# A change to a kernel

A Trainium2 kernel in raw Bass. Each change is traced through the code before it is run; then its result is given, and at the end why.

## The inputs

From the reference program:

~~~python
kernel_name = 'mk_adj_ffn_d1_adj_r2_6334aa'
_drawn_inputs = setup_inputs
def setup_inputs(seed: int=0):
    np.random.seed(seed)
    _w = jnp.asarray
    def _rec_inputs():
        import jax
        import jax.numpy as jnp
        _gk = jax.random.key(seed)
        x = -0.0002422 + 1 * jax.random.normal(jax.random.fold_in(_gk, 1), (32, 256, 512), jnp.float32)
        _w = (1.0 + jnp.arange(256, dtype=jnp.float32)) ** (-0.5)
        _w = _w / _w.mean()
        _pij = jnp.clip(0.03125 * _w[:, None] * _w[None, :], 0.0, 1.0)
        _a = jax.random.uniform(jax.random.fold_in(_gk, 2), (32, 256, 256)) < _pij
        adj = _a.astype(jnp.int32)
        return (x, adj)
    x, adj = _rec_inputs()
    def _L0_gnn_setup():
        import jax, jax.numpy as jnp
        import numpy as np
        IN_DIM = 512
        OUT_DIM = 512
        BATCH = 128
        NUM_OBJS = 100
        key = jax.random.key(seed)
        k1, k2, k3, k4, k5 = jax.random.split(key, 5)
        stdv = 1.0 / np.sqrt(OUT_DIM)
        feature = jax.random.normal(k1, (BATCH, NUM_OBJS, IN_DIM), dtype=jnp.float32)
        graph = jax.random.randint(k2, (BATCH, NUM_OBJS, NUM_OBJS), 0, 2, dtype=jnp.int32)
        weight = jax.random.uniform(k3, (IN_DIM, OUT_DIM), dtype=jnp.float32, minval=-stdv, maxval=stdv)
        wq = jax.random.uniform(k4, (IN_DIM, OUT_DIM), dtype=jnp.float32, minval=-stdv, maxval=stdv)
        wk = jax.random.uniform(k5, (IN_DIM, OUT_DIM), dtype=jnp.float32, minval=-stdv, maxval=stdv)
        return {'feature': feature, 'graph': graph, 'weight': weight, 'wq': wq, 'wk': wk}
    _L0_gnn_all = _L0_gnn_setup()
    _L0_gnn_in = {k: v for k, v in _L0_gnn_all.items() if k in ('weight', 'wq', 'wk')}
    del _L0_gnn_all
    def _L0_ffn_setup():
        import jax, jax.numpy as jnp
        import numpy as np
        CAPACITY_FACTOR = 0.5
        NUM_HEADS = 16
        key = jax.random.key(seed)
        ks = jax.random.split(key, 6)
        B, N, D = (4, 2048, 512)
        s = 1.0 / np.sqrt(D)
        return {'token_inputs': jax.random.normal(ks[0], (B, N, D), jnp.float32), 'Wg': jax.random.normal(ks[1], (D, 1), jnp.float32) * s, 'Wq': jax.random.normal(ks[2], (D, D), jnp.float32) * s, 'Wk': jax.random.normal(ks[3], (D, D), jnp.float32) * s, 'Wv': jax.random.normal(ks[4], (D, D), jnp.float32) * s, 'Wo': jax.random.normal(ks[5], (D, D), jnp.float32) * s}
    _L0_ffn_all = _L0_ffn_setup()
    _L0_ffn_in = {k: v for k, v in _L0_ffn_all.items() if k in ('Wg', 'Wq', 'Wk', 'Wv', 'Wo')}
    del _L0_ffn_all
    return {'x': x, 'adj': adj, 'L0_gnn_weight': _L0_gnn_in['weight'], 'L0_gnn_wq': _L0_gnn_in['wq'], 'L0_gnn_wk': _L0_gnn_in['wk'], 'L0_ffn_Wg': _L0_ffn_in['Wg'], 'L0_ffn_Wq': _L0_ffn_in['Wq'], 'L0_ffn_Wk': _L0_ffn_in['Wk'], 'L0_ffn_Wv': _L0_ffn_in['Wv'], 'L0_ffn_Wo': _L0_ffn_in['Wo']}
def setup_inputs(seed=0):
    import zlib
    import numpy as np
    out = dict(_drawn_inputs(seed))
    spreads = {}
    factors = {}
    for name, (base, spread) in spreads.items():
        noise = np.random.default_rng([zlib.crc32(name.encode()), seed]).standard_normal(out[name].shape)
        drawn = base * np.exp(spread * noise) if base else spread * noise
        out[name] = jnp.asarray(drawn.astype(out[name].dtype))
    for name, factor in factors.items():
        out[name] = (out[name] * factor).astype(out[name].dtype)
    return out
~~~

## The kernel

This version passes the check below. Parts that the changes do not touch are left out, as marked.

~~~python
import math
from contextlib import ExitStack
import concourse.bass as bass
from concourse import mybir
def gnn_then_routed_attention(nc, x, adj_t, gnn_w, gnn_wq_t, gnn_wk_t, gate_w, wq, wk, wv, wo, out):
    fp32, fp16, i32 = mybir.dt.float32, mybir.dt.float16, mybir.dt.int32
    ALU, ACT, AX = mybir.AluOpType, mybir.ActivationFunctionType, mybir.AxisListType
    BATCHES, TOKENS, DIM = x.shape
    P = 128
    TC = TOKENS // P
    KC = DIM // P
    PICKED = TOKENS // 2
    HEADS = 16
    DH = DIM // HEADS
    GROUPS = P // DH
    EPS = 1e-5
    TINY = 2.0 ** -126
    FOLD = 2.0 ** -15
    assert PICKED == P and TC == 2 and KC == 4 and GROUPS == KC
    ctx = ExitStack()
    with ctx:
        def sb(name, shape, dt=fp32):
            return ctx.enter_context(nc.sbuf_tensor(name, shape, dt))
        def sem(name):
            return ctx.enter_context(nc.semaphore(name))
        def pair(name, shape):
            return [sb(f"{name}_hi", shape, fp16), sb(f"{name}_lo", shape, fp16)]
        NW = 7
        W_SLOTS = 5
# ... lines 30 to 57 left out
        var_eps = [sb(f"var_eps{i}", [P, TC]) for i in range(2)]
        rstd = [sb(f"rstd{i}", [P, TC]) for i in range(2)]
        xn = sb("xn", [P, TC, DIM])
        xn_t = [pair(f"xn_t{i}", [P, KC, TOKENS]) for i in range(2)]
        xqk_t = pair("xqk_t", [P, KC, TOKENS])
        al_masked = sb("al_masked", [P, TC, TOKENS])
        al_relu = sb("al_relu", [P, TC, TOKENS])
        al_max = sb("al_max", [P, TC])
        al_bias = sb("al_bias", [P, TC])
        al_exp = sb("al_exp", [P, TC, TOKENS])
        al_sum = sb("al_sum", [P, TC])
        al_rec = sb("al_rec", [P, TC])
        alpha = pair("alpha", [P, TC, TOKENS])
        y = pair("y", [P, TC, DIM])
        xn2 = sb("xn2", [P, TC, DIM])
        xn2_s = pair("xn2_s", [P, TC, DIM])
        z_junk = sb("z_junk", [P, TC, DIM])
        z = sb("z", [P, TC])
        z_exp = sb("z_exp", [P, TC])
        z_den = sb("z_den", [P, TC])
        gate = sb("gate", [P, TC])
        gate_out = [sb(f"gate_out{i}", [P, TC]) for i in range(2)]
        cmp_junk = sb("cmp_junk", [P, TC, TOKENS], fp16)
        rank = sb("rank", [P, TC])
        pick = sb("pick", [P, TC, PICKED], fp16)
        pick_t = sb("pick_t", [P, TOKENS], fp16)
        sel_t = pair("sel_t", [P, KC, PICKED])
        q_t = pair("q_t", [P, KC, PICKED])
        k_t = pair("k_t", [P, KC, PICKED])
        v = sb("v", [P, HEADS, 2, DH], fp16)
        s_max = sb("s_max", [P, HEADS])
        s_bias = sb("s_bias", [P, HEADS])
        e = sb("e", [P, GROUPS, KC, PICKED])
        e_t = pair("e_t", [P, GROUPS, KC, PICKED])
        e_sum = sb("e_sum", [P, HEADS])
        o_rec = sb("o_rec", [P, HEADS])
        o_cross = sb("o_cross", [P, HEADS, DH])
        o_sum = sb("o_sum", [P, HEADS, DH])
        o_norm = sb("o_norm", [P, HEADS, DH])
        o_t = pair("o_t", [P, KC, PICKED])
        proj = pair("proj", [P, DIM])
        banks = [ctx.enter_context(nc.psum_tensor(f"bank{i}", [P, DIM], fp32)) for i in range(8)]
        S, B = banks[:4], banks[4:]
        ps_xqk = [S[0], S[1]]
        ps_ot = S[2]
        ps_z = S[2]
        ps_pick_t = S[2][:, 0:TOKENS // 2].bitcast(fp16)
        ps_proj = S[3]
        ps_alpha = S[3]
        ps_scores = S
        ps_et = S
        ps_out = [B[0], B[1]]
        ps_sel = [B[2], B[3]]
        ps_q, ps_k, ps_v = B[2], B[3], B[0]
        ps_y = [B[1], B[2]]
        ps_xt = [B[0], B[1]]
        ps_msg = [B[1], B[2]]
        ps_o = [B[3], B[0]]
        ps_bound = [B[2], B[2], S[2], B[2]]
        consts_zeroed = sem("consts_zeroed")
        consts_ready = sem("consts_ready")
        w_max_ready = sem("w_max_ready")
        w_top_psum = sem("w_top_psum")
        w_top_ready = sem("w_top_ready")
        w_diag_ready = sem("w_diag_ready")
        w_bound_psum = sem("w_bound_psum")
        w_bound_ready = sem("w_bound_ready")
        w_pow_ready = sem("w_pow_ready")
        w_rec_ready = sem("w_rec_ready")
        w_scale_ready = sem("w_scale_ready")
        w_hi_ready = sem("w_hi_ready")
        w_lo_ready = sem("w_lo_ready")
        w1_hi_ready = sem("w1_hi_ready")
        w_scaled_ready = sem("w_scaled_ready")
        w_scaled_by_pool = sem("w_scaled_by_pool")
        w_low_by_pool = sem("w_low_by_pool")
        qk_psum = sem("qk_psum")
        qk_hi_ready = sem("qk_hi_ready")
        qk_lo_ready = sem("qk_lo_ready")
        unscale_ready = sem("unscale_ready")
        stats1_ready = sem("stats1_ready")
        moments1_ready = sem("moments1_ready")
        var1_ready = sem("var1_ready")
        rstd1_ready = sem("rstd1_ready")
        xn_ready = sem("xn_ready")
        stats2_ready = sem("stats2_ready")
        moments2_ready = sem("moments2_ready")
        var2_ready = sem("var2_ready")
        rstd2_ready = sem("rstd2_ready")
        xn2_ready = sem("xn2_ready")
        xn2_hi_ready = sem("xn2_hi_ready")
# ... lines 149 to 169 left out
        z_ready = sem("z_ready")
# ... lines 171 to 187 left out
        k_lo_ready = sem("k_lo_ready")
        v_psum = sem("v_psum")
        v_hi_ready = sem("v_hi_ready")
        v_lo_ready = sem("v_lo_ready")
        scores_psum = sem("scores_psum")
# ... lines 193 to 203 left out
        ot_psum = sem("ot_psum")
        ot_hi_ready = sem("ot_hi_ready")
        ot_lo_ready = sem("ot_lo_ready")
        proj_psum = sem("proj_psum")
        proj_hi_ready = sem("proj_hi_ready")
# ... lines 209 to 216 left out
        WGROUPS = [(0, 2), (2, 3), (3, 6), (6, NW)]
# ... lines 218 to 220 left out
        def periods(engine, period):
            period(0, 0, 0, gnn=True, attn=False, tail=False, nxt=True)
            period(1, 0, 1, gnn=True, attn=True, tail=False, nxt=True)
            with engine.Fori(1, BATCHES // 2 - 1) as half:
                period(half * 2, half, 0, gnn=True, attn=True, tail=True, nxt=True)
                period(half * 2 + 1, half, 1, gnn=True, attn=True, tail=True, nxt=True)
            end = BATCHES // 2
            period(BATCHES - 2, end - 1, 0, gnn=True, attn=True, tail=True, nxt=True)
            period(BATCHES - 1, end - 1, 1, gnn=True, attn=True, tail=True, nxt=False)
            period(BATCHES, end, 0, gnn=False, attn=True, tail=True, nxt=False)
            period(BATCHES + 1, end, 1, gnn=False, attn=False, tail=True, nxt=False)
        def first(t):
            return isinstance(t, int) and t == 0
        def second(t):
            return isinstance(t, int) and t == 1
        def slot(half, par, back):
            return (par - back) % 2, half + (par - back) // 2
        block = ctx.enter_context(nc.Block())
        @block.sync
        def _(sp):
            def load_x(b, buf):
                sp.dma_start(x_in[buf][:, :, :], x_view[b]).then_inc(x_loaded[buf], 16)
            def load_adj(b, buf):
                sp.dma_start(adj_in[buf][:, :, :], adj_view[b]).then_inc(adj_loaded[buf], 16)
            def load_w(i, w):
                sp.dma_start(w_raw[:, i % W_SLOTS, :].rearrange("p (k n) -> p k n", k=KC),
                             w.rearrange("(k p) n -> p k n", p=P)).then_inc(w_loaded[i], 16)
# ... lines 248 to 255 left out
            for i, w in ((3, wq), (4, wk), (5, wv), (6, wo)):
                if i >= W_SLOTS:
                    sp.wait_ge(w_lo_ready, i - W_SLOTS + 1)
                load_w(i, w)
            def period(t, half, par, gnn, attn, tail, nxt):
                if nxt and attn:
                    sp.wait_ge(x_mid_ready, (t - 1) * TC + TC)
                    load_x(t + 1, slot(half, par, -1)[0])
                if tail:
                    sp.wait_ge(out_ready, (t - 2) * TC + TC)
                    buf = slot(half, par, 2)[0]
                    sp.dma_start(out_view[t - 2], x_mid[buf][:, :, :]).then_inc(out_stored[buf], 16)
                if gnn and not (isinstance(t, int) and t + 2 >= BATCHES):
                    sp.wait_ge(al_masked_ready, t + 1)
                    load_adj(t + 2, slot(half, par, -2)[0])
# ... lines 271 to 274 left out
        def _(pool):
# ... lines 276 to 290 left out
            def inverse_std(n, b, moments_ready, var_ready, rstd_ready):
                pool.wait_ge(moments_ready, b * TC + TC)
                pool.tensor_tensor(var_eps[n][:, :], moments[n][:, :, 1], eps[:, :], ALU.add)\
                    .then_inc(var_ready, 1)
                pool.wait_ge(var_ready, b + 1)
                pool.tensor_tensor(rstd[n][:, :], var_eps[n][:, :], half_neg[:, :], ALU.pow)\
                    .then_inc(rstd_ready, 1)
            def weight_low(i):
                pool.wait_ge(w_hi_ready, min(i + 1, NW))
                pool.tensor_tensor(w_split[i][1][:, :, :].rearrange("p k n -> p (k n)"), w_raw[:, i % W_SLOTS, :],
                                   w_split[i][0][:, :, :].rearrange("p k n -> p (k n)"), ALU.subtract)\
                    .then_inc(w_low_by_pool, 1)
            inverse_std(0, 0, moments1_ready, var1_ready, rstd1_ready)
            weight_low(2)
            def period(t, half, par, gnn, attn, tail, nxt):
                if tail:
                    for i in range(2):
                        pool.wait_ge(o_sum_ready, (t - 2) * 2 + i + 1)
                        pool.tensor_tensor(
                            o_norm[:, 8 * i:8 * i + 8, :], o_sum[:, 8 * i:8 * i + 8, :],
                            o_rec[:, 8 * i:8 * i + 8].unsqueeze(2).to_broadcast([P, 8, DH]),
                            ALU.mult).then_inc(o_norm_ready, 1)
                if attn:
# ... lines 314 to 331 left out
        def _(act):
            def high(dst, src, psum_sem, count, done, scale=1.0):
                act.wait_ge(psum_sem, count)
                act.activation(dst, src, ACT.Copy, scale=scale).then_inc(done, 1)
            def weight_high(i, k0, k1):
                act.activation(w_split[i][0][:, k0:k1, :].rearrange("p k n -> p (k n)"),
                               w_raw[:, i % W_SLOTS, k0 * DIM:k1 * DIM],
                               ACT.Copy, scale=w_scale[:, i:i + 1]).then_inc(w_hi_ready, 1)
            def scale_weight(i, g):
                act.wait_ge(w_scale_ready, g + 1)
                act.activation(w_raw[:, i % W_SLOTS, :], w_raw[:, i % W_SLOTS, :], ACT.Copy,
                               scale=w_scale[:, i:i + 1]).then_inc(w_scaled_ready, 1)
            def scaled_weight_high(i):
                act.wait_ge(w_scaled_ready, max(1, i - 2))
                act.activation(w_split[i][0][:, :, :].rearrange("p k n -> p (k n)"), w_raw[:, i % W_SLOTS, :],
                               ACT.Copy).then_inc(w_hi_ready, 1)
            def gnn_qk_high(k):
                high(gnn_qk[0][:, k, :], S[k][:, :], qk_psum, k + 1, qk_hi_ready, scale=FOLD)
            act.wait_ge(w_scale_ready, 1)
            weight_high(0, 0, KC // 2)
            weight_high(0, KC // 2, KC)
            gnn_qk_high(0)
            for i in range(2):
                high(xn_t[0][0][:, 2 * i:2 * i + 2, :].rearrange("p k n -> p (k n)"), ps_xt[i][:, :],
                     xt_psum, i + 1, xt_hi_ready)
            for k in range(1, KC):
# ... lines 358 to 360 left out
            def period(t, half, par, gnn, attn, tail, nxt):
                g, a, f = t, t - 1, t - 2
                if tail:
                    for i in range(2):
                        act.wait_ge(o_psum, f * 2 + i + 1)
                        act.activation(o_cross[:, 8 * i:8 * i + 8, :],
                                       ps_o[i][:, :].rearrange("p (h s d) -> p h s d", s=2, d=DH)[:, :, 1, :],
                                       ACT.Copy).then_inc(o_cross_ready, 1)
                    high(o_t[0][:, :, :].rearrange("p k n -> p (k n)"), ps_ot[:, :], ot_psum, f + 1, ot_hi_ready)
                def xqk_high(i):
                    high(xqk_t[0][:, 2 * i:2 * i + 2, :].rearrange("p k n -> p (k n)"), ps_xqk[i][:, :],
                         xqk_psum, g * 2 + i + 1, xqk_hi_ready)
                if gnn:
# ... lines 374 to 384 left out
                if second(t):
                    scale_weight(4, 2)
                    scaled_weight_high(4)
                if tail:
                    high(proj[0][:, :], ps_proj[:, :], proj_psum, f + 1, proj_hi_ready, scale=FOLD)
                if gnn and not second(t):
                    xqk_high(1)
                if attn:
                    if tail:
                        act.wait_ge(out_psum, f * TC + TC)
                    high(pick_t[:, :], ps_pick_t, pick_psum, a + 1, pick_t_ready)
                    high(sel_t[0][:, :, :].rearrange("p k n -> p (k n)"), ps_sel[0][:, :],
                         sel_psum, a * 2 + 1, sel_hi_ready)
                if second(t):
                    scale_weight(5, 2)
                    scaled_weight_high(5)
                if attn:
                    high(q_t[0][:, :, :].rearrange("p k n -> p (k n)"), ps_q[:, :], q_psum, a + 1, q_hi_ready)
                    high(k_t[0][:, :, :].rearrange("p k n -> p (k n)"), ps_k[:, :], k_psum, a + 1, k_hi_ready)
                def xt_high():
                    for i in range(2):
                        high(xn_t[1 - par][0][:, 2 * i:2 * i + 2, :].rearrange("p k n -> p (k n)"), ps_xt[i][:, :],
                             xt_psum, (g + 1) * 2 + i + 1, xt_hi_ready)
                if nxt and not first(t):
                    xt_high()
                if gnn:
                    act.wait_ge(al_bias_ready, g + 1)
                    for c in range(TC):
                        act.activation(al_exp[:, c, :], al_relu[:, c, :], ACT.Exp, bias=al_bias[:, c:c + 1],
                                       scale=unscale_alpha, accum_out=al_sum[:, c:c + 1]).then_inc(al_exp_ready, 1)
                def exponentials(i, j0=0, j1=KC):
                    act.wait_ge(s_bias_ready, a * GROUPS + i + 1)
                    for j in range(j0, j1):
                        h = 4 * i + j
                        head = GROUPS * j + i
                        last = act.activation(e[:, i, j, :], ps_scores[i][:, j * P:j * P + P], ACT.Exp,
                                              bias=s_bias[:, h:h + 1], scale=unscale_scores,
                                              accum_out=e_sum[:, head:head + 1])
                    if j1 == KC:
                        last.then_inc(e_ready, 1)
                if second(t):
                    act.wait_ge(w_scale_ready, 4)
                    weight_high(6, 0, KC)
                if attn:
                    exponentials(0)
                    exponentials(1)
                    high(v[:, :, 0, :], ps_v[:, :].rearrange("p (h d) -> p h d", d=DH),
                         v_psum, a + 1, v_hi_ready)
                    exponentials(2)
                    exponentials(3, 0, KC // 2)
                if gnn:
                    high(y[0][:, 1, :], ps_y[1][:, :], y_psum, g * TC + 2, y1_hi_ready)
                if attn:
                    exponentials(3, KC // 2, KC)
                if first(t):
                    xt_high()
                if attn:
                    for i in range(GROUPS):
                        high(e_t[0][:, i, :, :].rearrange("p k n -> p (k n)"), ps_et[i][:, :],
                             et_psum, a * GROUPS + i + 1, et_hi_ready)
            periods(act, period)
        @block.vector
        def _(dve):
            def low(dst, src, hi, hi_sem, count, done, scale=None):
                dve.wait_ge(hi_sem, count)
                if scale is None:
                    ins = dve.tensor_tensor(dst, src, hi, ALU.subtract)
                else:
                    ins = dve.scalar_tensor_tensor(out=dst, in0=src, scalar=scale, in1=hi,
                                                   op0=ALU.mult, op1=ALU.subtract)
                ins.then_inc(done, 1)
            def weight_maximum(i):
                dve.wait_ge(w_loaded[i], 16)
                dve.tensor_reduce(w_max[:, i:i + 1], w_raw[:, i % W_SLOTS, :], AX.X, ALU.max,
                                  apply_absolute_value=True).then_inc(w_max_ready, 1)
            def weight_tops(g):
                lo, up = WGROUPS[g]
                n = up - lo
                dve.wait_ge(w_top_psum, g + 1)
                dve.tensor_reduce(w_top[0:n, g:g + 1], ps_bound[g][0:n, 0:P], AX.X, ALU.max)\
                    .then_inc(w_top_ready, 1)
                dve.wait_ge(w_top_ready, g + 1)
                dve.tensor_scalar(w_diag[0:n, g, 0:n], ident[0:n, 0:n], w_top[0:n, g:g + 1], None, ALU.mult)\
                    .then_inc(w_diag_ready, 1)
            def weight_scales(g):
                lo, up = WGROUPS[g]
                n = up - lo
                dve.wait_ge(w_bound_psum, g + 1)
                dve.tensor_scalar(w_bound[:, lo:up], ps_bound[g][:, P:P + n], 1e-30, None, ALU.max)\
                    .then_inc(w_bound_ready, 1)
                dve.wait_ge(w_bound_ready, g + 1)
                dve.tensor_scalar(w_pow[:, lo:up].bitcast(i32), w_bound[:, lo:up].bitcast(i32), 0x7F800000, None,
                                  ALU.bitwise_and).then_inc(w_pow_ready, 1)
# ... lines 478 to 482 left out
            def weight_low(i, hi_sem, count, k0=0, k1=KC):
                low(w_split[i][1][:, k0:k1, :].rearrange("p k n -> p (k n)"),
                    w_raw[:, i % W_SLOTS, k0 * DIM:k1 * DIM],
                    w_split[i][0][:, k0:k1, :].rearrange("p k n -> p (k n)"), hi_sem, count, w_lo_ready,
                    scale=w_scale[:, i:i + 1])
            def gnn_qk_low(k):
                low(gnn_qk[1][:, k, :], S[k][:, :], gnn_qk[0][:, k, :], qk_hi_ready, k + 1, qk_lo_ready, scale=FOLD)
            def statistics_of(n, c, src, stats_ready):
                dve.bn_stats(stats[n][:, c, :], src[:, c, :]).then_inc(stats_ready, 1)
            def moments_of(n, moments_ready):
                dve.drain()
                for c in range(TC):
                    dve.bn_aggr(moments[n][:, c, :], stats[n][:, c, :]).then_inc(moments_ready, 1)
            def normalise(n, dst, src, b, rstd_ready, done):
                dve.wait_ge(rstd_ready, b + 1)
                for c in range(TC):
                    dve.tensor_scalar(dst[:, c, :], src[:, c, :], moments[n][:, c, 0:1], rstd[n][:, c:c + 1],
                                      ALU.subtract, ALU.mult).then_inc(done, 1)
            def xt_low(b, buf):
                for i in range(2):
                    low(xn_t[buf][1][:, 2 * i:2 * i + 2, :].rearrange("p k n -> p (k n)"), ps_xt[i][:, :],
                        xn_t[buf][0][:, 2 * i:2 * i + 2, :].rearrange("p k n -> p (k n)"),
                        xt_hi_ready, b * 2 + i + 1, xt_lo_ready)
# ... lines 506 to 518 left out
            for c in range(TC):
                statistics_of(0, c, x_in[0], stats1_ready)
            moments_of(0, moments1_ready)
            weight_low(0, w_hi_ready, 2)
            weight_low(1, w1_hi_ready, 2)
            normalise(0, xn, x_in[0], 0, rstd1_ready, xn_ready)
            weight_maximum(2)
            weight_tops(1)
            gnn_qk_low(0)
            xt_low(0, 0)
            weight_scales(1)
            for k in range(1, KC):
                gnn_qk_low(k)
            dve.wait_ge(w_scale_ready, 2)
            dve.tensor_scalar(unscale[:, 2:3], w_pow[:, 2:3], 1.0 / 32.0, None, ALU.mult).then_inc(unscale_ready, 1)
            weight_maximum(3)
            def period(t, half, par, gnn, attn, tail, nxt):
                g, a, f = t, t - 1, t - 2
                buf_g, _ = slot(half, par, 0)
                buf_a, half_a = slot(half, par, 1)
                buf_f, _ = slot(half, par, 2)
                if attn:
                    if tail:
                        dve.wait_ge(out_stored[buf_a], half_a * 16)
                    for c in range(TC):
                        dve.wait_ge(msg_psum, a * TC + c + 1)
                        dve.scalar_tensor_tensor(out=x_mid[buf_a][:, c, :], in0=ps_msg[c][:, :], scalar=unscale_w,
                                                 in1=x_in[buf_a][:, c, :], op0=ALU.mult, op1=ALU.add)\
                            .then_inc(x_mid_ready, 1)
                if tail:
                    for i in range(2):
                        dve.wait_ge(o_cross_ready, f * 2 + i + 1)
                        dve.tensor_tensor(o_sum[:, 8 * i:8 * i + 8, :],
                                          ps_o[i][:, :].rearrange("p (h s d) -> p h s d", s=2, d=DH)[:, :, 0, :],
                                          o_cross[:, 8 * i:8 * i + 8, :], ALU.add).then_inc(o_sum_ready, 1)
                if attn:
                    dve.wait_ge(x_mid_ready, a * TC + TC)
                    for c in range(TC):
                        statistics_of(1, c, x_mid[buf_a], stats2_ready)
                    moments_of(1, moments2_ready)
                if second(t):
                    weight_scales(2)
                    dve.scalar_tensor_tensor(out=unscale[:, 4:5], in0=w_pow[:, 3:4],
                                             scalar=1.0 / (1024.0 * math.sqrt(DH)), in1=w_pow[:, 4:5],
                                             op0=ALU.mult, op1=ALU.mult).then_inc(unscale_ready, 1)
                if tail:
                    low(o_t[1][:, :, :].rearrange("p k n -> p (k n)"), ps_ot[:, :],
                        o_t[0][:, :, :].rearrange("p k n -> p (k n)"), ot_hi_ready, f + 1, ot_lo_ready)
                if attn:
                    normalise(1, xn2, x_mid[buf_a], a, rstd2_ready, xn2_ready)
                    for c in range(TC):
                        dve.wait_ge(xn2_ready, a * TC + c + 1)
                        dve.scalar_tensor_tensor(out=z_junk[:, c, :], in0=xn2[:, c, :], scalar=1.0,
                                                 in1=gate_row[:, :], op0=ALU.mult, op1=ALU.mult,
                                                 accum_out=z[:, c:c + 1]).then_inc(z_ready, 1)
                def xqk_low(i):
                    low(xqk_t[1][:, 2 * i:2 * i + 2, :].rearrange("p k n -> p (k n)"), ps_xqk[i][:, :],
                        xqk_t[0][:, 2 * i:2 * i + 2, :].rearrange("p k n -> p (k n)"),
                        xqk_hi_ready, g * 2 + i + 1, xqk_lo_ready)
                if gnn:
                    xqk_low(0)
                if second(t):
                    xqk_low(1)
                if attn:
                    dve.wait_ge(z_psum, a + 1)
                    for c in range(TC):
                        dve.scalar_tensor_tensor(out=cmp_junk[:, c, :], in0=ps_z[:, 0:TOKENS], scalar=z[:, c:c + 1],
                                                 in1=tie[:, c, :], op0=ALU.subtract, op1=ALU.is_gt,
                                                 accum_out=rank[:, c:c + 1]).then_inc(rank_ready, 1)
                    for c in range(TC):
                        dve.wait_ge(rank_ready, a * TC + c + 1)
                        dve.tensor_scalar(pick[:, c, :], rank_row[:, :], rank[:, c:c + 1], None, ALU.is_equal)\
                            .then_inc(pick_ready, 1)
                if tail:
                    low(proj[1][:, :], ps_proj[:, :], proj[0][:, :], proj_hi_ready, f + 1, proj_lo_ready, scale=FOLD)
                if gnn and not second(t):
                    xqk_low(1)
                if attn:
                    dve.wait_ge(z_exp_ready, a + 1)
                    dve.tensor_scalar(z_den[:, :], z_exp[:, :], 1.0, None, ALU.add).then_inc(z_den_ready, 1)
                    if second(t):
                        weight_low(3, w_hi_ready, 4)
                    dve.wait_ge(sel_psum, a * 2 + 2)
                    dve.tensor_copy(sel_t[1][:, :, :].rearrange("p k n -> p (k n)"), ps_sel[1][:, :])\
                        .then_inc(sel_lo_ready, 1)
                    dve.wait_ge(z_den_ready, a + 1)
                    dve.reciprocal(gate[:, :], z_den[:, :]).then_inc(gate_ready, 1)
                def output_gate():
                    dve.wait_ge(gate_ready, a + 1)
                    dve.tensor_scalar(gate_out[buf_a][:, :], gate[:, :], unscale_out, None, ALU.mult)\
                        .then_inc(gate_out_ready, 1)
                if attn and not second(t):
                    output_gate()
                if tail:
                    for c in range(TC):
                        dve.wait_ge(out_psum, f * TC + c + 1)
                        dve.scalar_tensor_tensor(out=x_mid[buf_f][:, c, :], in0=ps_out[c][:, :],
                                                 scalar=gate_out[buf_f][:, c:c + 1], in1=x_mid[buf_f][:, c, :],
                                                 op0=ALU.mult, op1=ALU.add).then_inc(out_ready, 1)
                if nxt:
                    buf_n, half_n = slot(half, par, -1)
# ... lines 620 to 629 left out
                if attn:
                    low(q_t[1][:, :, :].rearrange("p k n -> p (k n)"), ps_q[:, :],
                        q_t[0][:, :, :].rearrange("p k n -> p (k n)"), q_hi_ready, a + 1, q_lo_ready)
                    low(k_t[1][:, :, :].rearrange("p k n -> p (k n)"), ps_k[:, :],
                        k_t[0][:, :, :].rearrange("p k n -> p (k n)"), k_hi_ready, a + 1, k_lo_ready)
                if gnn:
                    dve.wait_ge(alpha_psum, g + 1)
                    dve.wait_ge(adj_loaded[buf_g], half * 16 + 16)
                    dve.scalar_tensor_tensor(out=al_masked[:, :, :].rearrange("p c n -> p (c n)"),
                                             in0=adj_in[buf_g][:, :, :].rearrange("p c n -> p (c n)"), scalar=0.0,
                                             in1=ps_alpha[:, :], op0=ALU.not_equal, op1=ALU.mult)\
                        .then_inc(al_masked_ready, 1)
                    dve.wait_ge(al_masked_ready, g + 1)
                    for c in range(TC):
                        dve.tensor_scalar(al_relu[:, c, :], al_masked[:, c, :], 0.0, None, ALU.max, ALU.max,
                                          accum_out=al_max[:, c:c + 1]).then_inc(al_relu_ready, 1)
                    dve.wait_ge(al_relu_ready, g * TC + TC)
                    dve.tensor_scalar(al_bias[:, :], al_max[:, :], unscale_alpha, -1.0, ALU.mult, ALU.mult)\
                        .then_inc(al_bias_ready, 1)
                if first(t):
                    normalise(0, xn, x_in[buf_n], g + 1, rstd1_ready, xn_ready)
                if second(t):
                    weight_tops(3)
                if nxt and not first(t):
                    xt_low(g + 1, 1 - par)
                if second(t):
                    weight_scales(3)
                    dve.scalar_tensor_tensor(out=unscale[:, 6:7], in0=w_pow[:, 5:6], scalar=1.0 / (1024.0 * FOLD),
                                             in1=w_pow[:, 6:7], op0=ALU.mult, op1=ALU.mult).then_inc(unscale_ready, 1)
                    dve.wait_ge(unscale_ready, 4)
                    output_gate()
                if attn:
                    dve.wait_ge(scores_psum, a + 1)
                    for i in range(GROUPS):
                        dve.tensor_reduce(s_max[:, 4 * i:4 * i + 4],
                                          ps_scores[i][:, :].rearrange("p (j n) -> p j n", n=P), AX.X, ALU.max)\
                            .then_inc(s_max_ready, 1)
                        dve.wait_ge(s_max_ready, a * GROUPS + i + 1)
                        dve.tensor_scalar(s_bias[:, 4 * i:4 * i + 4], s_max[:, 4 * i:4 * i + 4], unscale_scores, -1.0,
                                          ALU.mult, ALU.mult).then_inc(s_bias_ready, 1)
                if gnn:
                    dve.wait_ge(al_exp_ready, g * TC + TC)
                    dve.reciprocal(al_rec[:, :], al_sum[:, :]).then_inc(al_rec_ready, 1)
                    dve.wait_ge(al_rec_ready, g + 1)
                    for c in range(TC):
                        dve.tensor_scalar(alpha[0][:, c, :], al_exp[:, c, :], al_rec[:, c:c + 1], None, ALU.mult)\
                            .then_inc(alpha_hi_ready, 1)
                    for c in range(TC):
                        low(alpha[1][:, c, :], al_exp[:, c, :], alpha[0][:, c, :], alpha_hi_ready,
                            g * TC + c + 1, alpha_lo_ready, scale=al_rec[:, c:c + 1])
                if attn:
                    low(v[:, :, 1, :], ps_v[:, :].rearrange("p (h d) -> p h d", d=DH), v[:, :, 0, :],
                        v_hi_ready, a + 1, v_lo_ready)
                if gnn:
                    dve.wait_ge(y_psum, g * TC + 1)
                    dve.tensor_copy(y[0][:, 0, :], ps_y[0][:, :]).then_inc(y0_hi_ready, 1)
                    low(y[1][:, 0, :], ps_y[0][:, :], y[0][:, 0, :], y0_hi_ready, g + 1, y_lo_ready)
                    low(y[1][:, 1, :], ps_y[1][:, :], y[0][:, 1, :], y1_hi_ready, g + 1, y_lo_ready)
                if first(t):
                    xt_low(g + 1, 1 - par)
                    weight_maximum(5)
                    weight_tops(2)
                if attn:
                    dve.wait_ge(e_ready, a * GROUPS + GROUPS)
                    dve.reciprocal(o_rec[:, :], e_sum[:, :]).then_inc(o_rec_ready, 1)
                    for i in range(GROUPS):
                        low(e_t[1][:, i, :, :].rearrange("p k n -> p (k n)"), ps_et[i][:, :],
                            e_t[0][:, i, :, :].rearrange("p k n -> p (k n)"), et_hi_ready,
                            a * GROUPS + i + 1, et_lo_ready)
            dve.wait_ge(unscale_ready, 2)
            dve.wait_ge(gate_row_loaded, 16)
            periods(dve, period)
        @block.tensor
        def _(pe):
            PASSES = ((0, 0), (0, 1), (1, 0))
            def product(dst, steps, lhs, rhs, passes=range(3)):
                for n in passes:
                    l, r = PASSES[n]
                    for k in range(steps):
                        last = pe.matmul(dst, lhs(l, k), rhs(r, k), start=(n == 0 and k == 0),
                                         stop=(n == 2 and k == steps - 1))
                return last
            def weight_rows(g):
                lo, up = WGROUPS[g]
                pe.transpose(ps_bound[g][0:up - lo, 0:P], w_max[:, lo:up], ident[:, :]).then_inc(w_top_psum, 1)
            def weight_bounds(g):
                lo, up = WGROUPS[g]
                n = up - lo
                pe.wait_ge(w_diag_ready, g + 1)
                pe.matmul(ps_bound[g][:, P:P + n], ones[0:n, :], w_diag[0:n, g, 0:n], start=True, stop=True)\
                    .then_inc(w_bound_psum, 1)
            def transpose_x(b):
                pe.wait_ge(xn_ready, b * TC + TC)
                for i in range(2):
                    for k in (2 * i, 2 * i + 1):
                        for c in range(TC):
                            at = (k % 2) * TOKENS + c * P
                            last = pe.transpose(ps_xt[i][:, at:at + P], xn[:, c, k * P:k * P + P], ident[:, :])
                    last.then_inc(xt_psum, 1)
# ... lines 729 to 732 left out
            def gnn_qk_product(k, passes):
                return product(S[k][:, :], KC, lambda p, o: w_split[0][p][:, o, k * P:k * P + P],
                               lambda p, o: w_split[1][p][:, o, :], passes)
# ... lines 736 to 751 left out
            pe.wait_ge(qk_lo_ready, 1)
            def head_scores(tiles, groups):
                for j in tiles:
                    for n, (l, r) in enumerate(PASSES):
                        for i in groups:
                            rows = slice(i * DH, i * DH + DH)
                            last = pe.matmul(ps_scores[i][:, j * P:j * P + P], q_t[l][rows, j, :], k_t[r][rows, j, :],
                                             start=(n == 0), stop=(n == 2))
                return last
            def project(passes):
                return product(ps_proj[:, :], KC, lambda p, k: o_t[p][:, k, :],
                               lambda p, k: w_split[6][p][:, k, :], passes)
            def period(t, half, par, gnn, attn, tail, nxt):
                g, a, f = t, t - 1, t - 2
                x_t = xn_t[par]
                def xqk(j, passes=range(3)):
                    return product(ps_xqk[j // 2][:, (j % 2) * TOKENS:(j % 2 + 1) * TOKENS], KC,
                                   lambda p, k: gnn_qk[p][:, k, j * P:j * P + P], lambda p, k: x_t[p][:, k, :],
                                   passes)
                def scores_t(m):
                    return product(ps_alpha[:, m * TOKENS:(m + 1) * TOKENS], KC,
                                   lambda p, k: x_t[p][:, k, m * P:m * P + P], lambda p, k: xqk_t[p][:, k, :])
                if gnn:
                    pe.wait_ge(xt_lo_ready, g * 2 + 2)
                    if first(t):
                        xqk(0, range(2))
                        pe.wait_ge(qk_lo_ready, KC)
                        xqk(0, (2,))
                    else:
                        xqk(0)
                    if second(t):
                        weight_bounds(2)
                if gnn:
                    xqk(1, range(2))
                if tail:
                    pe.wait_ge(o_norm_ready, f * 2 + 2)
                    for k in range(KC):
                        last = pe.transpose(ps_ot[:, k * P:k * P + P],
                                            o_norm[:, :, :].rearrange("p h d -> p (h d)")[:, k * P:k * P + P],
                                            ident[:, :])
                    last.then_inc(ot_psum, 1)
                if gnn:
                    xqk(1, (2,)).then_inc(xqk_psum, 1)
                    xqk(2)
                if tail:
                    pe.wait_ge(ot_lo_ready, f + 1)
                    project(range(2))
                if second(t):
                    xqk(3).then_inc(xqk_psum, 1)
                if attn:
                    pe.wait_ge(z_ready, a * TC + TC)
                    for c in range(TC):
                        last = pe.transpose(ps_z[:, c * P:c * P + P], z[:, c:c + 1].to_broadcast([P, P]), ident[:, :])
                    last.then_inc(z_psum, 1)
                if tail:
                    project((2,)).then_inc(proj_psum, 1)
                if gnn and not second(t):
                    xqk(3).then_inc(xqk_psum, 1)
                if second(t):
                    pe.wait_ge(xqk_lo_ready, g * 2 + 2)
                    scores_t(0)
                def pick_part(p):
                    for k in range(KC):
                        for c in range(TC):
                            last = pe.matmul(ps_sel[p][:, k * P:k * P + P], xn2_s[p][:, c, k * P:k * P + P],
                                             pick[:, c, :], start=(c == 0), stop=(c == TC - 1))
                    last.then_inc(sel_psum, 1)
                if attn:
                    pe.wait_ge(pick_ready, a * TC + TC)
                    for c in range(TC):
                        last = pe.transpose(ps_pick_t[:, c * P:c * P + P], pick[:, c, :], ident16[:, :])
                    last.then_inc(pick_psum, 1)
                    pe.wait_ge(xn2_hi_ready, a * TC + TC)
                    pick_part(0)
                if tail:
                    pe.wait_ge(proj_lo_ready, f + 1)
                    for c in range(TC):
                        for p in range(2):
                            last = pe.matmul(ps_out[c][:, :], pick_t[:, c * P:c * P + P], proj[p][:, :],
                                             start=(p == 0), stop=(p == 1))
                        last.then_inc(out_psum, 1)
                if attn:
                    pe.wait_ge(xn2_lo_ready, a * TC + TC)
                    pick_part(1)
                if gnn and not second(t):
                    pe.wait_ge(xqk_lo_ready, g * 2 + 2)
                    scores_t(0)
                if second(t):
                    scores_t(1).then_inc(alpha_psum, 1)
                if attn:
                    pe.wait_ge(sel_hi_ready, a + 1)
                    pe.wait_ge(sel_lo_ready, a + 1)
                    for w, ps, done in ((3, ps_q, q_psum), (4, ps_k, k_psum)):
                        if second(t) and w == 3:
                            pe.wait_ge(w_lo_ready, 3)
                        if second(t) and w == 4:
                            pe.wait_ge(w_low_by_pool, 2)
                        for j in range(KC):
                            last = product(ps[:, j * P:j * P + P], KC, lambda p, k: w_split[w][p][:, k, j * P:j * P + P],
                                           lambda p, k: sel_t[p][:, k, :])
                        last.then_inc(done, 1)
                if gnn and not second(t):
                    scores_t(1).then_inc(alpha_psum, 1)
                if nxt and not first(t):
                    if tail:
                        pe.wait_ge(out_ready, f * TC + TC)
                    transpose_x(g + 1)
                if attn:
# ... lines 860 to 873 left out
                    if nxt:
                        pe.wait_ge(xt_lo_ready, (g + 1) * 2 + 1)
                    elif tail:
                        pe.wait_ge(out_ready, f * TC + TC)
                    if second(t):
                        pe.wait_ge(w_low_by_pool, 3)
                    product(ps_v[:, :], KC, lambda p, k: sel_t[p][:, k, :], lambda p, k: w_split[5][p][:, k, :])\
                        .then_inc(v_psum, 1)
                if gnn:
                    if second(t):
# ... lines 884 to 911 left out
                if attn:
                    pe.wait_ge(et_lo_ready, a * GROUPS + GROUPS)
                    pe.wait_ge(v_lo_ready, a + 1)
                    for i in range(2):
                        for h in range(8 * i, 8 * i + 8):
                            at = (h - 8 * i) * 2 * DH
                            pe.matmul(ps_o[i][:, at:at + 2 * DH], e_t[0][:, h % GROUPS, h // GROUPS, :],
                                      v[:, h, :, :].rearrange("p s d -> p (s d)"), start=True, stop=False)
                            last = pe.matmul(ps_o[i][:, at:at + DH], e_t[1][:, h % GROUPS, h // GROUPS, :],
                                             v[:, h, 0, :], start=False, stop=True)
                        last.then_inc(o_psum, 1)
# ... lines 923 to 925 left out
_NAMES = ["x", "adj_t", "gnn_w", "gnn_wq_t", "gnn_wk_t", "gate_w", "wq", "wk", "wv", "wo"]
def kernel(x, adj, L0_gnn_weight, L0_gnn_wq, L0_gnn_wk, L0_ffn_Wg, L0_ffn_Wq, L0_ffn_Wk, L0_ffn_Wv, L0_ffn_Wo):
# ... lines 928 to 938 left out
    for name, a in zip(_NAMES, given):
        a = _np.ascontiguousarray(a)
        arrays[f"in_{name}"] = a
        args.append(nc.dram_tensor(f"in_{name}", a.shape, _mybir.dt.from_np(a.dtype), kind="ExternalInput").ap())
    args.append(nc.dram_tensor("out_0", given[0].shape, _mybir.dt.float32, kind="ExternalOutput").ap())
# ... lines 944 to 947 left out
~~~

## The check

Each version is built for the chip and then run in the instruction-level simulator with its race detector on. The run must end, and the outputs must be finite and agree with the reference within bounds. A version can fail by a data race, a semaphore race, a deadlock, NaN or inf, wrong values, a read of memory that it has not written, or a refusal by the build. The simulator fills memory that was never written with NaN and refuses most reads of bytes that still belong to an earlier tile. The race detector takes semaphore waits and drains, with what follows from them, as order. Queue order serves between TensorE's matmuls and transposes, except in the row-tile case below; on another engine it does not order a compute instruction's write after an earlier compute instruction's read, whatever the distance. It also counts as data races, when nothing orders them, two engines on one PSUM bank and 32-partition quadrant, reads included; two matmuls from different row tiles of one tiling mode into one bank and quadrant; and two Pool instructions in which different Q7 cores both read or both write the same 16 partitions, the cores being counted from each operand's start partition. A wait on an engine's compute instruction covers its earlier compute instructions. Most reads of SBUF or PSUM bytes last written under another tensor's name are refused, padding included.

## Change 1, to the kernel above

~~~diff
--- before.py
+++ after.py
@@ -428,8 +428,6 @@
                 if attn:
                     exponentials(0)
                     exponentials(1)
-                    high(v[:, :, 0, :], ps_v[:, :].rearrange("p (h d) -> p h d", d=DH),
-                         v_psum, a + 1, v_hi_ready)
                     exponentials(2)
                     exponentials(3, 0, KC // 2)
                 if gnn:
@@ -561,9 +559,6 @@
                     dve.scalar_tensor_tensor(out=unscale[:, 4:5], in0=w_pow[:, 3:4],
                                              scalar=1.0 / (1024.0 * math.sqrt(DH)), in1=w_pow[:, 4:5],
                                              op0=ALU.mult, op1=ALU.mult).then_inc(unscale_ready, 1)
-                if tail:
-                    low(o_t[1][:, :, :].rearrange("p k n -> p (k n)"), ps_ot[:, :],
-                        o_t[0][:, :, :].rearrange("p k n -> p (k n)"), ot_hi_ready, f + 1, ot_lo_ready)
                 if attn:
                     normalise(1, xn2, x_mid[buf_a], a, rstd2_ready, xn2_ready)
                     for c in range(TC):
@@ -571,6 +566,9 @@
                         dve.scalar_tensor_tensor(out=z_junk[:, c, :], in0=xn2[:, c, :], scalar=1.0,
                                                  in1=gate_row[:, :], op0=ALU.mult, op1=ALU.mult,
                                                  accum_out=z[:, c:c + 1]).then_inc(z_ready, 1)
+                if tail:
+                    low(o_t[1][:, :, :].rearrange("p k n -> p (k n)"), ps_ot[:, :],
+                        o_t[0][:, :, :].rearrange("p k n -> p (k n)"), ot_hi_ready, f + 1, ot_lo_ready)
                 def xqk_low(i):
                     low(xqk_t[1][:, 2 * i:2 * i + 2, :].rearrange("p k n -> p (k n)"), ps_xqk[i][:, :],
                         xqk_t[0][:, 2 * i:2 * i + 2, :].rearrange("p k n -> p (k n)"),
@@ -678,6 +676,9 @@
                         low(alpha[1][:, c, :], al_exp[:, c, :], alpha[0][:, c, :], alpha_hi_ready,
                             g * TC + c + 1, alpha_lo_ready, scale=al_rec[:, c:c + 1])
                 if attn:
+                    dve.wait_ge(v_psum, a + 1)
+                    dve.tensor_copy(v[:, :, 0, :], ps_v[:, :].rearrange("p (h d) -> p h d", d=DH))\
+                        .then_inc(v_hi_ready, 1)
                     low(v[:, :, 1, :], ps_v[:, :].rearrange("p (h d) -> p h d", d=DH), v[:, :, 0, :],
                         v_hi_ready, a + 1, v_lo_ready)
                 if gnn:
@@ -794,7 +795,7 @@
                     xqk(1, (2,)).then_inc(xqk_psum, 1)
                     xqk(2)
                 if tail:
-                    pe.wait_ge(ot_lo_ready, f + 1)
+                    pe.wait_ge(ot_hi_ready, f + 1)
                     project(range(2))
                 if second(t):
                     xqk(3).then_inc(xqk_psum, 1)
@@ -804,6 +805,7 @@
                         last = pe.transpose(ps_z[:, c * P:c * P + P], z[:, c:c + 1].to_broadcast([P, P]), ident[:, :])
                     last.then_inc(z_psum, 1)
                 if tail:
+                    pe.wait_ge(ot_lo_ready, f + 1)
                     project((2,)).then_inc(proj_psum, 1)
                 if gnn and not second(t):
                     xqk(3).then_inc(xqk_psum, 1)
~~~

### Trace

1. The hunks.
- Hunk 1 removes ScalarE's `high(v[:, :, 0, :], ps_v ...)`, with its wait on `v_psum` and its increment of `v_hi_ready`; `ps_v` is B[0].
- Hunks 2 and 3 move VectorE's `low(o_t[1], ps_ot, ...)` behind `normalise(1, ...)` and the `z` loop. It reads `ps_ot` = S[2], waits on `ot_hi_ready` and increments `ot_lo_ready`.
- Hunk 4 adds a VectorE wait on `v_psum` and a `tensor_copy` from B[0] into `v[:, :, 0, :]`, incrementing `v_hi_ready`.
- Hunk 5 makes TensorE's `project(range(2))` wait on `ot_hi_ready` instead of `ot_lo_ready`.
- Hunk 6 puts `pe.wait_ge(ot_lo_ready, f + 1)` before `project((2,))`, after the `ps_z` transposes.

2. Does `project` read `o_t[1]` too early? `PASSES = ((0, 0), (0, 1), (1, 0))` and `lhs` is `o_t[p][:, k, :]` with p = l. Passes 0 and 1 have l = 0 and read only `o_t[0]`, written by ScalarE's `high(o_t[0] ...)`, which increments `ot_hi_ready`. Pass 2 reads `o_t[1]` and now has `ot_lo_ready` in front of it. Both semaphores rise once per tail period: at t = 2 the count is 1, at t = 33 it is 32. The SBUF reads are covered.

3. Who shares S[2]? `ps_ot = S[2]` and `ps_z = S[2]`. TensorE writes columns 0..511 through four transposes into `ps_ot`, the last incrementing `ot_psum`. Later in the same period it runs `pe.transpose(ps_z[:, c * P:c * P + P], ...)`, columns 0..127 and 128..255, on all 128 partitions. VectorE's `low` reads `ps_ot[:, :]`, the whole bank. Is that read ordered before the `ps_z` writes?

4. The old order. TensorE waited on `ot_lo_ready, f + 1` before `project(range(2))`, ahead of the `ps_z` transposes. In addition, the `low` stood before the instructions that increment `z_ready`, so `pe.wait_ge(z_ready, a * TC + TC)` covered it as an earlier VectorE instruction. The change removes both orderings.

5. Period t = 2, with g = 2, a = 1, f = 0; `tail` and `attn` first hold together here.
- TensorE, from the `ps_ot` transposes: `xqk(1, (2,))`, `xqk(2)`, wait `ot_hi_ready >= 1`, `project(range(2))`, wait `z_ready >= 4`, two transposes into S[2], increment `z_psum`, then wait `ot_lo_ready >= 1`.
- VectorE: the `z` loop raises `z_ready` to 3 and then 4. The next instruction is the `low`, after `ot_hi_ready >= 1`, reading S[2].
- `ot_hi_ready >= 1` orders only ScalarE's read of S[2] before the transposes. `z_ready >= 4` comes from an instruction earlier than the `low`, so it releases TensorE just as VectorE begins the read.
- The only wait on `ot_lo_ready` comes after the writes. All TensorE lines of this stretch are printed, and none orders the pair.

The Trainium skill, "PSUM — Partial Sum Buffer", states that a TensorE write and a VectorE read on one bank and quadrant at once raise a collision, even at disjoint columns. Here columns 0..255 overlap as well, so `o_t[1]` for k = 0 and 1 may be formed from broadcast `z` values. This is a write unordered with a read of S[2].

6. Later periods. At t = 10, a = 9 and f = 8: TensorE waits `ot_hi_ready >= 9` and `z_ready >= 20`, with the same gap. At t = 32 (a = 31, f = 30, `z_ready >= 64`) it recurs. At t = 33 `attn` is false, so no `ps_z` write exists. Periods 0 and 1 have no `tail`.

7. Does a cycle form? The `low` waits on `ot_hi_ready`, which needs `ot_psum`, which needs Pool's `o_norm_ready`, which needs VectorE's earlier `o_sum_ready`. None of these depends on `z_psum` or `ot_lo_ready`. TensorE's wait on `ot_lo_ready` is met before VectorE reaches its `z_psum` wait. Nothing blocks.

8. The new copy. It reads fp32 PSUM on VectorE as its one PSUM input and writes fp16 to SBUF, shapes [128, 16, 32] on both sides, which is legal. `v_psum >= a + 1` orders it after the `ps_v` product. The following `low` waits `v_hi_ready >= a + 1` before reading `v[:, :, 0, :]`, which closes the same-engine read after write; the count stays one per attention period.
- The overwrite of `v` follows the previous period's `ps_o` matmuls, because `v_psum` comes from a later TensorE matmul.
- TensorE's readers wait on `v_lo_ready`, which also precedes the `ps_o[1]` writes into B[0].
- The neighbours are `low(alpha[1] ...)` on SBUF and the `ps_y` reads on B[1] and B[2], none on B[0].

9. The wait lost by ScalarE is `v_psum >= a + 1`. `exponentials(2)` and `(3)` wait on `s_bias_ready`, the `y` copy on `y_psum` and the `e_t` copies on `et_psum`, so each shown instruction keeps its own guard. TensorE lines 860 to 873 and 884 to 911 are left out, and the finding does not rest on them.

10. Weighing. Counts, shapes and operands hold, and no deadlock appears. The pair from step 5 is unordered on every schedule, first at t = 2. The race detector should report it at the access, before any comparison of values. The forecast is a data race on PSUM bank S[2] between the `ps_z` transposes and the moved `low` of `o_t[1]`.

Verdict before the run: it fails with a data race (chance of passing: 3 in 100).

### Result

The version failed with a data race.

~~~text
PsumBankConflict: PSUM bank conflict (core 0): PE WRITE(bank2) and the earlier DVE READ(bank2) both use PSUM bank 2, partitions 0-31, and nothing orders them: the earlier instruction is DVE instruction #144 and engine PE is only synchronized with DVE instructions through #143.
Prior Instruction I-1103 : DVE TensorTensor wait:S[ot_hi_ready]>=R[DVE_tmp_1065] out=[dt.float16@o_t_lo_set:[[512, 128], [1, 512]]] in=[dt.float32@bank2_set:[[512, 128], [1, 512]], dt.float16@o_t_hi_set:[[512, 128], [1, 512]]] op=AluOpType.subtract  update:S[ot_lo_ready]++1
Current Instruction I-2330 :  PE Matmult wait:S[z_ready]>=R[PE_tmp_2327] out=[dt.float32@bank2_set:[[512, 128], [1, 128]]] in=[dt.float32@ident_set:[[128, 128], [1, 128]], dt.float32@z_set:[[2, 128], [0, 128]]] start_tensor_calc=True stop_tensor_calc=True is_transpose=True tile_size=(128, 128) tile_position=(0, 0) 
~~~

## Trying a fix

Step 5 found it: DVE instruction #144, the moved `low`, reads bank2, and PE is synchronized only through #143, the last `z_ready` instruction. The `ot_lo_ready` wait must precede the `ps_z` transposes; there it keeps both moves and the early `project(range(2))`.

~~~diff
--- before.py
+++ after.py
@@ -800,4 +800,6 @@
                 if second(t):
                     xqk(3).then_inc(xqk_psum, 1)
+                if tail:
+                    pe.wait_ge(ot_lo_ready, f + 1)
                 if attn:
                     pe.wait_ge(z_ready, a * TC + TC)
@@ -806,5 +808,4 @@
                     last.then_inc(z_psum, 1)
                 if tail:
-                    pe.wait_ge(ot_lo_ready, f + 1)
                     project((2,)).then_inc(proj_psum, 1)
                 if gnn and not second(t):
~~~

The wait now orders the whole VectorE read of S[2] before either transpose, and still precedes `project((2,))`, including at t = 33, where `attn` is false. The `low` needs nothing from `z_psum`, so no cycle forms, and the count f + 1 is unchanged. The remaining risk is a fault hidden behind the first, around the new `v` copy or in left-out TensorE lines; the printed guards make that unlikely. Chance of passing: 93 in 100.

The patched version passed the check.

The patched version passed in the second run and was not run on a chip. The wait on `ot_lo_ready` before the `ps_z` transposes cures the fault. The early `project(range(2))` and the later `low` stay; given up is any overlap of that `low` with the transposes, which one bank forbids. Placing the `low` before the last `z` product would order the pair too. No run tested the `v` hunks alone.

## Why change 1 failed

The passing kernel ordered the pair twice: by the wait on `ot_lo_ready` ahead of `project(range(2))`, and by `z_ready`, which then came from later VectorE instructions. The rule is in the message and in the Trainium skill, "PSUM — Partial Sum Buffer": two engines may not use one bank and quadrant unordered.

A chip could be harmed too (not run): the transposes can overwrite columns 0 to 255 before the `low` has read them.

The trace in hindsight. The forecast was right, by the right cause. Step 5 decided it: `z_ready` comes from an instruction before the `low`.

Step 9 left the lost `v_psum` wait partly open over left-out TensorE lines. The patched version keeps that edit and the moved `v` copy, so neither fails the check. The trace named no second fault, and the patched version showed none.

To carry over. When a PSUM read is moved later in its engine's queue, or the wait on its semaphore is moved later on TensorE, list every name that maps to that bank. Check that every later access by another engine under any of those names, in the same quadrant, is still ordered after the read: for instance by a wait on the read or on a later compute instruction of the reading engine, directly or through a chain of waits.
